# A change to a kernel

A Trainium2 kernel in Tile. Each change is traced through the code before it is run; then its result is given, and at the end why.

## The inputs

From the reference program:

~~~python
kernel_name = 'mk_adj_resnorm_d4_adj_256_a861c8'
~~~

The reference program's inputs, by name, type and shape:

~~~text
x: float32 [128, 64, 256]
adj: float32 [128, 64, 64]
nodemask: float32 [128, 64]
L0_gnn_weight: float32 [5, 256, 256]
L0_gnn_w_ih: float32 [768, 256]
L0_gnn_w_hh: float32 [768, 256]
L0_gnn_b_ih: float32 [768]
L0_gnn_b_hh: float32 [768]
L1_gnn_epsilon: float32 []
L1_gnn_W1: float32 [256, 1024]
L1_gnn_b1: float32 [1024]
L1_gnn_rms_weight: float32 [1024]
L1_gnn_W2: float32 [1024, 256]
L1_gnn_b2: float32 [256]
L3_gnn_W_w: float32 [256, 256]
L3_gnn_W_b: float32 [256]
L3_gnn_a_w: float32 [512]
L3_gnn_a_b: float32 [1]
~~~

## The kernel

This version passes the check below.

~~~python
from collections import deque
from contextlib import ExitStack
import numpy as np
import concourse.bass as bass
import concourse.tile as tile
from concourse import mybir
from concourse.masks import make_identity
from concourse._compat import with_exitstack
F32 = mybir.dt.float32
I32 = mybir.dt.int32
AF = mybir.ActivationFunctionType
OP = mybir.AluOpType
P = 128
LN_EPS = 1e-5
RMS_EPS = 1e-6
MIN_NORM = 1e-15
MAX_ARG = float(np.float32(1 - 1e-7))
MAX_NORM = 1.0 - 0.004
SERIES_BELOW = 0.25
BANKS = 8
class Buf:
    def __init__(self, make, slot=None, bank=False):
        self.make, self.slot, self.bank = make, slot, bank
        self.ap, self.uses, self.left = None, [], 0
    def __getitem__(self, i):
        return self.tile()[i]
    def tile(self):
        if self.ap is None:
            self.ap = self.make()
        return self.ap
class Op:
    __slots__ = ("eng", "us", "run", "stream", "n", "kb", "need", "then", "bufs", "opens", "id", "way")
    def __init__(self, eng, us, run, stream, n, kb):
        self.eng, self.us, self.run, self.stream, self.n, self.kb = eng, us, run, stream, n, kb
        self.need, self.then, self.bufs, self.opens, self.id, self.way = 0, [], (), None, 0, 0.0
class Plan:
    def __init__(self, flow):
        self.flow = flow
        ops = [o for s in flow.streams for o in s]
        self.need = [o.need for o in ops]
        self.at = [0.0] * len(ops)
        self.uses = {}
        self.clock = dict.fromkeys(flow.AHEAD, 0.75)
        self.queues = [{e: deque(o for o in s if o.eng == e) for e in self.clock} for s in flow.streams]
        self.banks = [0.0] * BANKS
        self.left, self.first, self.bus, self.done = len(ops), 0, 0.0, 0.0
        self.lands = [0.0] * flow.TRANSFERS
        self.past, self.order = None, []
    def copy(self):
        c = Plan.__new__(Plan)
        c.flow, c.need, c.at, c.uses = self.flow, self.need.copy(), self.at.copy(), self.uses.copy()
        c.clock, c.banks, c.lands = self.clock.copy(), self.banks.copy(), self.lands.copy()
        c.queues = [{e: d.copy() for e, d in q.items()} if self.first <= s < self.first + 2 * self.flow.WINDOW else q
                    for s, q in enumerate(self.queues)]
        c.left, c.first, c.bus, c.done = self.left, self.first, self.bus, self.done
        c.past, c.order = (self.past, self.order), []
        return c
    def advance(self, until, rank):
        flow, need, at, clock, banks = self.flow, self.need, self.at, self.clock, self.banks
        while self.left and clock["PE"] < until:
            best = None
            for s in range(self.first, min(self.first + flow.WINDOW, len(self.queues))):
                for e, q in self.queues[s].items():
                    opened = False
                    for _, o in zip(range(flow.AHEAD[e]), q):
                        t = max(clock[e], at[o.id])
                        if o.opens is not None:
                            if opened or not banks or need[o.id]:
                                opened = True
                                continue
                            t = max(t, banks[0])
                        elif need[o.id]:
                            continue
                        elif o.kb and e != "POOL":
                            t = max(t, self.lands[0])
                        key = (t, *rank(s, o))
                        if best is None or key < best[0]:
                            best = key, o
            if best is None:
                return False
            t, o = best[0][0], best[1]
            self.queues[o.stream][o.eng].remove(o)
            self.order.append(o)
            end = t + o.us
            clock[o.eng] = end
            if o.eng == "PE":
                self.done += o.us
            if o.opens is not None:
                banks.pop(0)
            for b in o.bufs:
                n = self.uses.get(b, b.left) - 1
                self.uses[b] = n
                if not n:
                    banks.append(end + flow.hop(o.eng, "PE"))
                    banks.sort()
            if o.kb:
                self.bus = max(self.bus, end + flow.DMA[0]) + o.kb / flow.DMA[1]
                end = self.bus + flow.DMA[2]
                if o.eng != "POOL":
                    self.lands = [*self.lands[1:], end]
            for u in o.then:
                need[u.id] -= 1
                at[u.id] = max(at[u.id], end + flow.hop(o.eng, u.eng))
            self.left -= 1
            while self.first < len(self.queues) and not any(self.queues[self.first].values()):
                self.first += 1
        return True
    def bound(self):
        now = self.clock["PE"]
        end = max(now - self.done + self.flow.work, *self.clock.values())
        for q in self.queues[self.first:]:
            for d in q.values():
                if d:
                    end = max(end, max(self.at[d[0].id], now) + d[0].way)
        return end
class Flow:
    AHEAD = {"PE": 32, "DVE": 10, "ACT": 10, "POOL": 4, "SP": 2}
    HOPS = {"from PE": 0.25, "to PE": 0.3, "else": 0.1}
    DMA = (2.0, 330.0, 1.0)
    TRANSFERS = 8
    WINDOW, STRETCH, WIDTH, LAG = 4, 25.0, 8, 40.0
    def __init__(self):
        self.streams, self.slots = [], {}
    def stream(self):
        self.ops = []
        self.streams.append(self.ops)
    def op(self, eng, us, run, w=(), r=(), kb=0):
        o = Op(eng, us, run, len(self.streams) - 1, len(self.ops), kb)
        before = set()
        for accesses, writes in ((r, False), (w, True)):
            for a in accesses:
                b, part = a if isinstance(a, tuple) else (a, None)
                if not b.uses and b.slot is not None:
                    ring = self.slots.setdefault(b.slot[0], deque(maxlen=b.slot[1]))
                    if len(ring) == b.slot[1]:
                        before.update(u[0] for u in ring[0].uses)
                    ring.append(b)
                for u, p, wr in b.uses:
                    if (wr or writes) and (p is None or part is None or p == part):
                        before.add(u)
        before.discard(o)
        touched = set()
        for accesses, writes in ((r, False), (w, True)):
            for a in accesses:
                b, part = a if isinstance(a, tuple) else (a, None)
                if b.bank and not b.uses:
                    o.opens = b
                b.uses.append((o, part, writes))
                if b not in touched:
                    touched.add(b)
                    b.left += 1
        o.bufs = [b for b in touched if b.bank]
        o.need = len(before)
        for u in before:
            u.then.append(o)
        self.ops.append(o)
    def hop(self, e, to):
        if e == to:
            return 0.0
        return self.HOPS["from PE" if e == "PE" else "to PE" if to == "PE" else "else"]
    def ways(self):
        for i, o in enumerate(o for s in self.streams for o in s):
            o.id = i
        path = {}
        for ops in self.streams:
            longest = 0.0
            for o in reversed(ops):
                path[o] = o.us + max((path[u] + self.hop(o.eng, u.eng) for u in o.then if u.stream == o.stream), default=0.0)
                o.way = longest = max(longest, path[o])
        self.work = sum(o.us for ops in self.streams for o in ops if o.eng == "PE")
    def issue(self):
        self.ways()
        ranks = (lambda s, o: (s, o.n), lambda s, o: (s if o.kb else -s, o.n), lambda s, o: (self.LAG * s - o.way, s, o.n))
        plans, until = [Plan(self)], 0.0
        while any(p.left for p in plans):
            until += self.STRETCH
            found = {}
            for p in plans:
                for rank in ranks:
                    c = p.copy()
                    if c.advance(until, rank):
                        found.setdefault((round(c.bound(), 3), c.left), c)
            plans = [found[k] for k in sorted(found)[:self.WIDTH]]
        p, parts = plans[0], []
        past = (p.past, p.order)
        while past is not None:
            parts.append(past[1])
            past = past[0]
        for part in reversed(parts):
            for o in part:
                o.run()
@with_exitstack
def kernel_body(
    ctx: ExitStack,
    tc: tile.TileContext,
    x: bass.AP,
    adj: bass.AP,
    nodemask: bass.AP,
    w_msg: bass.AP,
    w_ih: bass.AP,
    w_hh: bass.AP,
    b_ih: bass.AP,
    b_hh: bass.AP,
    epsilon: bass.AP,
    w1: bass.AP,
    b1: bass.AP,
    rms_w: bass.AP,
    w2: bass.AP,
    b2: bass.AP,
    att_w: bass.AP,
    att_b: bass.AP,
    a_w: bass.AP,
    a_b: bass.AP,
    out: bass.AP,
):
    nc = tc.nc
    B, N, D = x.shape
    L = w_msg.shape[0]
    H = w1.shape[1]
    assert 2 * N == P and D == 2 * P and H % P == 0 and B % 8 == 0
    NB = 4
    G = 2 * NB
    R = NB * P
    KD = D // P
    KH = H // P
    NG = B // G
    NBLK = B // 2
    NF = 3
    HR = R // 2
    const = ctx.enter_context(tc.tile_pool(name="const", bufs=1))
    work = ctx.enter_context(tc.tile_pool(name="work", bufs=1))
    small = ctx.enter_context(tc.tile_pool(name="small", bufs=2))
    psum = ctx.enter_context(tc.tile_pool(name="psum", bufs=BANKS, space=bass.MemoryType.PSUM))
    flow = Flow()
    quads = [slice(t * N, (t + 1) * N) for t in range(2)]
    def fixed(shape, name):
        return Buf(lambda: const.tile(shape, F32, name=name))
    def bank(name):
        return Buf(lambda: psum.tile([P, 512], F32, tag="bank", name=name), bank=True)
    def bufs(tag):
        return 2 if tag == "h" else 1
    def unit(tag, s, name, shape=(P, R), bufs=1):
        t = f"{tag}{s}"
        return Buf(lambda: work.tile(list(shape), F32, tag=t, name=name, bufs=bufs), slot=(t, bufs))
    def matmul(o, lhsT, rhs, k, nk):
        nc.tensor.matmul(o, lhsT, rhs, start=(k == 0), stop=(k == nk - 1))
    def pe(n, run, w, r):
        flow.op("PE", {512: 0.86, 256: 0.435, 257: 0.44, 128: 0.23}.get(n, 0.3), run, w, r)
    def turn(run, w, r):
        flow.op("PE", 0.11, run, w, r)
    def dve(n, run, w, r):
        flow.op("DVE", 0.16 + 0.00105 * n, run, w, r)
    def act(n, run, w, r):
        flow.op("ACT", 0.27 + 0.00077 * n, run, w, r)
    def pool(us, run, w, r=()):
        flow.op("POOL", us, run, w, r)
    x_rows = x.rearrange("(g b t) n d -> g (t n) b d", b=NB, t=2)
    out_rows = out.rearrange("(g b t) n d -> g (t n) b d", b=NB, t=2)
    adj_blocks = adj.rearrange("(g b t) i j -> g t i b j", b=NB, t=2)
    edge = [fixed([P, NB, P], f"edge{s}") for s in range(NF)]
    def blocks_of(t):
        return t.rearrange("p (b d) -> p b d", d=D)
    def tiles_of(t):
        return t.rearrange("p (b n) -> p b n", n=P)
    def over(t, n):
        return t.unsqueeze(1).to_broadcast([P, n, t.shape[-1]])
    loads = {}
    def load(g):
        s = g % NF
        xt = unit("B", s, f"x_{g}", (P, NB, D))
        flow.op("SP", 0.5, lambda: nc.sync.dma_start(xt.tile(), x_rows[g]), [xt], kb=512)
        for t in range(2):
            q = quads[t]
            flow.op("SP", 0.75, lambda q=q, t=t: nc.sync.dma_start(edge[s][q, :, q], adj_blocks[g, t]),
                    [(edge[s], t)], kb=64)
        loads[g] = xt
    flow.stream()
    for s in range(NF):
        nc.vector.memset(edge[s].tile(), 0.0)
    ident_t = const.tile([P, P], F32, name="ident")
    make_identity(nc, ident_t)
    ident = Buf(lambda: ident_t)
    ones = const.tile([P, 1], F32, name="ones")
    nc.vector.memset(ones, 1.0)
    one4 = const.tile([P, NB], F32, name="one4")
    nc.vector.memset(one4, 1.0)
    p_half = const.tile([P, NB], F32, name="p_half")
    nc.vector.memset(p_half, 0.5)
    m_half = const.tile([P, NB], F32, name="m_half")
    nc.vector.memset(m_half, -0.5)
    eps2 = const.tile([P, 2, NB], F32, name="eps2")
    nc.vector.memset(eps2[:, 0, :], LN_EPS)
    nc.vector.memset(eps2[:, 1, :], 0.0)
    pow2 = const.tile([P, 2, NB], F32, name="pow2")
    nc.vector.memset(pow2[:, 0, :], -0.5)
    nc.vector.memset(pow2[:, 1, :], 0.5)
    load(0)
    def gate_w(name):
        return fixed([P, KD, D], name)
    a12, na22, w_hn = gate_w("a12"), gate_w("na22"), gate_w("w_hn")
    a11, s1, s2, s3, s4, w_in = ([gate_w(f"{n}_{l}") for l in range(L)] for n in ("a11", "s1", "s2", "s3", "s4", "w_in"))
    wattT = fixed([P, KD, D + 3], "wattT")
    NV = 3 * KD
    NC = 2 * NV + 2 * KH
    cols = fixed([P, NC], "cols")
    half_b = fixed([P, NV], "half_b")
    nm = fixed([P, NBLK], "nm")
    vecs = fixed([NC, P], "vecs")
    nmr = fixed([NBLK, P], "nmr")
    at = 0
    for v, n in ((b_ih, NV), (b_hh, NV), (b1, KH), (rms_w, KH)):
        flow.op("POOL", 0.55, lambda v=v, n=n, at=at: nc.gpsimd.dma_start(
            vecs[at:at + n, :], v.rearrange("(c p) -> c p", p=P)), [(vecs, at)], kb=3)
        at += n
    flow.op("POOL", 0.55, lambda: nc.gpsimd.dma_start(nmr.tile(), nodemask.rearrange("(k t) n -> k (t n)", t=2)),
            [nmr], kb=32)
    S = NF - 1
    raw_of = {}
    def raw_in(src, eng, tag, i, n):
        q = {"SP": nc.sync, "ACT": nc.scalar}[eng]
        raw = unit(tag, S, f"raw_{src.tensor.name}{i}", (P, n, D), bufs(tag))
        flow.op(eng, 0.6, lambda: q.dma_start(
            raw.tile(), src.rearrange("(c p) d -> p c d", p=P)[:, 4 * i:4 * i + n, :]), [raw], kb=128 * n)
        raw_of[src.tensor.name, i] = raw
    wms = []
    def wm_in(l):
        wm = unit("UVZRU"[l], S - l // 4, f"wm{l}", (P, KD, D))
        flow.op("SP", 0.6, lambda: nc.sync.dma_start(
            wm.tile(), w_msg[l].rearrange("(k p) e -> p k e", p=P)), [wm], kb=256)
        wms.append(wm)
    raw_in(w_hh, "ACT", "h", 0, 4)
    raw_in(w_ih, "ACT", "A", 0, 4)
    raw_in(w_ih, "ACT", "B", 1, 2)
    warm = const.tile([P, NB], F32, name="warm")
    flow.op("ACT", 1.5, lambda: nc.scalar.activation(warm, one4, AF.Tanh))
    ps_x = bank("ps_x")
    for i in range(16):
        pe(128, lambda i=i: nc.tensor.transpose(ps_x[:, i % 4 * P:(i % 4 + 1) * P], ident.tile(), ident.tile()), [ps_x], [ident])
    raw_in(w_hh, "SP", "h", 1, 2)
    wm_in(0)
    load(1)
    for l in range(1, L):
        wm_in(l)
    raw_in(att_w, "SP", "adjT", 0, 2)
    ps_c = bank("ps_cols")
    turn(lambda: nc.tensor.transpose(ps_c[:, :NC], vecs.tile(), ident[:NC, :NC]), [ps_c], [vecs, ident])
    dve(32, lambda: nc.vector.tensor_copy(cols.tile(), ps_c[:, :NC]), [cols], [ps_c])
    ps_n = bank("ps_nm")
    turn(lambda: nc.tensor.transpose(ps_n[:, :NBLK], nmr.tile(), ident[:NBLK, :NBLK]), [ps_n], [nmr, ident])
    dve(32, lambda: nc.vector.tensor_copy(nm.tile(), ps_n[:, :NBLK]), [nm], [ps_n])
    def halves():
        nc.vector.tensor_add(half_b[:, :2 * KD], cols[:, :2 * KD], cols[:, NV:NV + 2 * KD])
        nc.vector.tensor_copy(half_b[:, 2 * KD:], cols[:, NV + 2 * KD:2 * NV])
        nc.vector.tensor_scalar(half_b.tile(), half_b.tile(), 0.5, None, OP.mult)
    dve(300, halves, [half_b], [cols])
    def turned(src, nf, out_of):
        for i in range((nf + 3) // 4):
            n = min(4, nf - 4 * i)
            for k in range(KD):
                ps = bank("ps_w")
                raw = raw_of[src.tensor.name, i]
                for c in range(n):
                    turn(lambda ps=ps, raw=raw, c=c, k=k: nc.tensor.transpose(
                        ps[:, c * P:(c + 1) * P], raw[:, c, k * P:(k + 1) * P], ident.tile()), [ps], [raw, ident])
                out_of(i, k, ps)
    def hh_out(i, k, ps):
        if i == 0:
            dve(256, lambda: nc.vector.tensor_copy(a12[:, k, :], ps[:, :D]), [(a12, k)], [ps])
            dve(256, lambda: nc.vector.tensor_scalar(na22[:, k, :], ps[:, D:], -1.0, None, OP.mult), [(na22, k)], [ps])
        else:
            dve(256, lambda: nc.vector.tensor_copy(w_hn[:, k, :], ps[:, :D]), [(w_hn, k)], [ps])
    wihT = [unit(("agg", "y")[k], S, f"wihT{k}", (P, 3 * D)) for k in range(KD)]
    def ih_out(i, k, ps):
        n = 512 if i == 0 else D
        act(n, lambda: nc.scalar.copy(wihT[k][:, i * 512:i * 512 + n], ps[:, :n]), [(wihT[k], i)], [ps])
    turned(w_hh, 3 * KD, hh_out)
    turned(w_ih, 3 * KD, ih_out)
    for l in range(L):
        ps = bank("ps_wmT")
        for e in range(KD):
            for k in range(KD):
                turn(lambda ps=ps, e=e, k=k, l=l: nc.tensor.transpose(
                    ps[:, (e * KD + k) * P:(e * KD + k + 1) * P], wms[l][:, k, e * P:(e + 1) * P], ident.tile()),
                    [ps], [wms[l], ident])
        wmT = unit("h", S, f"wmT{l}", (P, KD, D), 2)
        dve(512, lambda ps=ps, wmT=wmT: nc.vector.tensor_copy(
            wmT.tile(), ps.tile().rearrange("p (e d) -> p e d", d=D)), [wmT], [ps])
        a21 = unit("AB"[l % 2], S, f"a21_{l}", (P, KD, D))
        for k in range(KD):
            for i, n in ((0, 2 * D), (1, D)):
                ps = bank("ps_wmih")
                for e in range(KD):
                    pe(n, lambda ps=ps, wmT=wmT, e=e, k=k, i=i, n=n: matmul(
                        ps[:, :n], wmT[:, e, k * P:(k + 1) * P], wihT[e][:, i * 512:i * 512 + n], e, KD),
                        [ps], [wmT, (wihT[e], i)])
                for dst, at in (((a11[l], 0), (a21, D)) if i == 0 else ((w_in[l], 0),)):
                    act(256, lambda ps=ps, k=k, dst=dst, at=at: nc.scalar.copy(dst[:, k, :], ps[:, at:at + D]),
                        [(dst, k)], [ps])
        def sums(e, us, l=l, a21=a21):
            v = nc.vector if e == "DVE" else nc.gpsimd
            for o, x0, x1 in ((s1[l], a21, na22), (s2[l], s1[l], a11[l]), (s3[l], a11[l], a21), (s4[l], a12, s2[l])):
                flow.op(e, us, lambda o=o, x0=x0, x1=x1: v.tensor_sub(o.tile(), x0.tile(), x1.tile()), [o], [x0, x1])
        sums("DVE", 0.7) if l == 0 else sums("POOL", 1.32)
    w1s = fixed([P, KD, H], "w1s")
    flow.op("SP", 0.6, lambda: nc.sync.dma_start(w1s.tile(), w1.rearrange("(k p) h -> p k h", p=P)), [w1s], kb=1024)
    w2s = fixed([P, KH, D], "w2s")
    flow.op("SP", 0.6, lambda: nc.sync.dma_start(w2s.tile(), w2.rearrange("(k p) d -> p k d", p=P)), [w2s], kb=1024)
    turned(att_w, KD, lambda i, k, ps: dve(256, lambda: nc.vector.tensor_copy(wattT[:, k, :D], ps[:, :D]),
                                           [(wattT, k)], [ps]))
    def everywhere(v, n, name, more=0):
        t = fixed([P, n + more], name)
        flow.op("POOL", 0.55, lambda: nc.gpsimd.dma_start(
            t[:, :n], bass.AP(tensor=v.tensor, offset=v.offset, ap=[[0, P], [1, n]])), [t], kb=n / 2)
        return t
    eps_c = everywhere(epsilon, 1, "eps_c")
    b2_r = everywhere(b2, D, "b2_r")
    wb_r = everywhere(att_b, D, "wb_r", 3)
    a_r = everywhere(a_w, 2 * D, "a_r")
    ab_c = everywhere(a_b, 1, "ab_c")
    def bih(i):
        return cols[:, i:i + 1]
    def b1c(c):
        return cols[:, 2 * NV + c:2 * NV + c + 1]
    def rmsc(c):
        return cols[:, 2 * NV + KH + c:2 * NV + KH + c + 1]
    junk_d = fixed([P, D], "junk_d")
    junk_a = fixed([P, D], "junk_a")
    pool(0.11, lambda: nc.gpsimd.memset(wattT[:, :, D:D + 1], 0.0), [(wattT, D)])
    pool(0.11, lambda: nc.gpsimd.memset(wb_r[:, D:D + 1], 1.0), [wb_r])
    for i in range(2):
        for o, k in ((wattT[:, 0, :], 0), (wattT[:, 1, :], 1), (wb_r.tile(), None)):
            src = wb_r if k is None else (wattT, k)
            dve(256, lambda o=o, i=i: nc.vector.scalar_tensor_tensor(
                junk_d.tile(), o[:, :D], 1.0, a_r[:, i * D:(i + 1) * D], OP.mult, OP.mult,
                accum_out=o[:, D + 1 + i:D + 2 + i]), [src if k is None else (wattT, (k, i))], [src, a_r])
    def group(g):
        s = g % NF
        def tiny(name, shape=(P, NB), dt=F32):
            t = f"{name}{s}"
            return Buf(lambda: small.tile(list(shape), dt, tag=t, name=f"{name}_{g}"), slot=(t, 2))
        def u(tag, name, shape=(P, R)):
            return unit(tag, s, f"{name}_{g}", shape, bufs(tag))
        def rows(tag, name):
            return u(tag, name, (P, NB, D))
        def half(n):
            return slice(n * HR, (n + 1) * HR)
        def feats_of(dst, src, n):
            ps = bank("ps_T")
            for j in range(2):
                for c in range(KD):
                    turn(lambda j=j, c=c: nc.tensor.transpose(
                        ps[:, c * HR + j * P:c * HR + (j + 1) * P], src[:, 2 * n + j, c * P:(c + 1) * P], ident.tile()),
                        [ps], [(src, 2 * n + j)])
            act(512, lambda: nc.scalar.copy(dst[:, :, half(n)], blocks_of(ps.tile())), [(dst, n)], [ps])
        def rows_of(src, n):
            ps = bank("ps_hr")
            for j in range(2):
                for c in range(KD):
                    turn(lambda j=j, c=c: nc.tensor.transpose(
                        ps[:, j * D + c * P:j * D + (c + 1) * P],
                        src[:, c, (2 * n + j) * P:(2 * n + j + 1) * P], ident.tile()), [ps], [(src, n)])
            return ps
        def aggregate(dst, src, b0, n):
            ps = bank("ps_agg")
            for j in range(2):
                for c in range(KD):
                    pe(128, lambda j=j, c=c: matmul(
                        ps[:, c * HR + j * P:c * HR + (j + 1) * P], src[:, b0 + j, c * P:(c + 1) * P],
                        ed[:, 2 * n + j, :], 0, 1), [ps], [(src, b0 + j), ed])
            act(512, lambda: nc.scalar.copy(dst[:, :, half(n)], blocks_of(ps.tile())), [(dst, n)], [ps])
            return ps
        def product(ps, w, v, first, last, r):
            for c in range(KD):
                for k in range(KD):
                    pe(256, lambda c=c, k=k: nc.tensor.matmul(
                        ps[:, c * HR:(c + 1) * HR], w[:, k, c * P:(c + 1) * P], v(k),
                        start=first and c == k == 0, stop=last and c == k == KD - 1, skip_group_check=True),
                        [ps], [w, r])
        def layer_norm(y, tag, name, norm=None):
            st, mv = tiny("st", (P, NB, 6)), tiny("mv", (P, NB, 2))
            ve, rstd = tiny("ve", (P, 2, NB)), tiny("rstd", (P, 2, NB))
            for b in range(NB):
                dve(256, lambda b=b: nc.vector.bn_stats(st[:, b, :], y[:, b, :]), [(st, b)], [(y, b)])
                dve(4, lambda b=b: nc.vector.bn_aggr(mv[:, b, :], st[:, b, :]), [(mv, b)], [(st, b)])
            m = 2 if norm else 1
            dve(4, lambda: nc.vector.tensor_tensor(
                ve[:, :m, :], over(mv[:, :, 1], m), eps2[:, :m, :], OP.add), [ve], [mv])
            pool(1.1, lambda: nc.gpsimd.tensor_tensor(rstd[:, :m, :], ve[:, :m, :], pow2[:, :m, :], OP.pow), [rstd], [ve])
            if norm:
                dve(4, lambda: nc.vector.scalar_tensor_tensor(
                    norm.tile(), rstd[:, 1, :], float(np.sqrt(D)), rstd[:, 0, :], OP.mult, OP.mult), [norm], [rstd])
            o = rows(tag, f"x_{name}")
            off = tiny("off")
            dve(4, lambda: nc.vector.scalar_tensor_tensor(
                off.tile(), mv[:, :, 0], -1.0, rstd[:, 0, :], OP.mult, OP.mult), [off], [mv, rstd])
            for b in range(NB):
                if b % 2:
                    act(300, lambda b=b: nc.scalar.activation(
                        o[:, b, :], y[:, b, :], AF.Identity, bias=off[:, b:b + 1], scale=rstd[:, 0, b:b + 1]),
                        [(o, b)], [(y, b), off, rstd])
                else:
                    dve(240, lambda b=b: nc.vector.tensor_scalar(
                        o[:, b, :], y[:, b, :], mv[:, b, 0:1], rstd[:, 0, b:b + 1], OP.subtract, OP.mult),
                        [(o, b)], [(y, b), mv, rstd])
            return o
        if g >= 2:
            load(g)
        xt = loads.pop(g)
        ed = edge[s]
        ps = bank("ps_adjT")
        for b in range(NB):
            turn(lambda ps=ps, b=b: nc.tensor.transpose(ps[:, b * P:(b + 1) * P], ed[:, b, :], ident.tile()),
                 [ps], [ed])
        adjT = u("adjT", "adjT", (P, NB, P))
        dve(512, lambda ps=ps: nc.vector.tensor_copy(adjT.tile(), tiles_of(ps.tile())), [adjT], [ps])
        for t in range(2):
            q = quads[t]
            dve(128, lambda q=q: nc.vector.tensor_scalar(ed[q, :, q], ed[q, :, q], 0.0, None, OP.not_equal),
                [(ed, t)], [(ed, t)])
        hT = u("h", "hT", (P, KD, R))
        for n in range(2):
            feats_of(hT, xt, n)
        def gated(l, h):
            agg = u("agg", f"agg{l}", (P, KD, R))
            hr = rows("B", f"hr{l}") if l else xt
            hnb = u("y", f"hnb{l}", (P, KD, R))
            def sides(n):
                if l:
                    ps = rows_of(h, n)
                    act(512, lambda: nc.scalar.copy(hr[:, 2 * n:2 * n + 2, :], blocks_of(ps.tile())),
                        [(hr, 2 * n), (hr, 2 * n + 1)], [ps])
                p_agg = aggregate(agg, hr, 2 * n, n)
                p_hn = bank("p_hn")
                product(p_hn, w_hn, lambda k: h[:, k, half(n)], True, True, (h, n))
                for c in range(KD):
                    act(300, lambda c=c: nc.scalar.activation(
                        hnb[:, c, half(n)], p_hn[:, c * HR:(c + 1) * HR], AF.Identity,
                        bias=half_b[:, 2 * KD + c:2 * KD + c + 1], scale=0.5), [(hnb, (n, c))], [p_hn, half_b])
                return p_agg
            hN = u("h", f"hT{l}", (P, KD, R))
            tA, tB = (u(i, f"t{i}_{l}", (P, 2 * KD, HR)) for i in "AB")
            t1, t2, t3, t4 = (tA, 0), (tA, 1), (tB, 0), (tB, 1)
            a = agg
            def view(t):
                return t[0][:, t[1] * KD:(t[1] + 1) * KD, :]
            def minus(o, x0, x1, r):
                dve(512, lambda: nc.vector.tensor_sub(view(o), x0(), x1()), [o], r)
            def of(t, n):
                return lambda: t[:, :, half(n)]
            def k_of(t, n):
                return lambda k: t[:, k, half(n)]
            def k_view(t):
                return lambda k: t[0][:, t[1] * KD + k, :]
            p1, pu, pv, pw = bank("p_r0"), bank("p_u"), bank("p_v"), bank("p_w")
            p_in = [bank("p_in"), bank("p_in")]
            uu, uz, uv, ur = (u(t, f"{t}_{l}", (P, KD, HR)) for t in ("ZUVR" if l % 2 else "UZVR"))
            def plus(o, ps, x):
                dve(512, lambda: nc.vector.tensor_add(o.tile(), blocks_of(ps.tile()), x.tile()), [o], [ps, x])
            def tanh_half(o, src, i, r):
                for c in range(KD):
                    act(256, lambda c=c: nc.scalar.activation(
                        o[:, c, :], src(c), AF.Tanh, bias=half_b[:, i * KD + c:i * KD + c + 1], scale=0.5),
                        [(o, c)], [r, half_b])
            def inplace(o):
                return lambda c: o[:, c, :]
            def new_n(n, t):
                dve(512, lambda: nc.vector.scalar_tensor_tensor(
                    t.tile(), t.tile(), 1.0, hnb[:, :, half(n)], OP.add, OP.mult), [t], [t, (hnb, (n, 0)), (hnb, (n, 1))])
                dve(512, lambda: nc.vector.tensor_add(t.tile(), blocks_of(p_in[n].tile()), t.tile()), [t], [t, p_in[n]])
                for c in range(KD):
                    act(256, lambda c=c: nc.scalar.activation(t[:, c, :], t[:, c, :], AF.Tanh, bias=bih(2 * KD + c)),
                        [(t, c)], [(t, c), cols])
                dve(512, lambda: nc.vector.tensor_sub(hN[:, :, half(n)], h[:, :, half(n)], t.tile()), [(hN, n)], [(h, n), t])
            def new_state(n, t, z):
                dve(512, lambda: nc.vector.scalar_tensor_tensor(
                    hN[:, :, half(n)], z.tile(), 1.0, hN[:, :, half(n)], OP.add, OP.mult), [(hN, n)], [(hN, n), z])
                dve(512, lambda: nc.vector.scalar_tensor_tensor(
                    hN[:, :, half(n)], hN[:, :, half(n)], 0.5, t.tile(), OP.mult, OP.add), [(hN, n)], [(hN, n), t])
            sides(0)
            product(p1, a11[l], k_of(a, 0), True, False, (a, 0))
            act(420, lambda: nc.scalar.copy(uu.tile(), blocks_of(p1.tile())), [uu], [p1])
            product(p_in[0], w_in[l], k_of(a, 0), True, True, (a, 0))
            product(p1, a12, k_of(h, 0), False, True, (h, 0))
            tanh_half(ur, lambda c: p1[:, c * HR:(c + 1) * HR], 0, p1)
            new_n(0, ur)
            p_a2 = sides(1)
            a2 = lambda: blocks_of(p_a2.tile())
            minus(t1, a2, of(a, 0), [p_a2, (a, 0)])
            minus(t2, of(h, 1), lambda: view(t1), [(h, 1), t1])
            minus(t3, of(h, 1), a2, [(h, 1), p_a2])
            minus(t4, lambda: view(t2), of(h, 0), [t2, (h, 0)])
            product(pu, s2[l], k_view(t2), True, True, t2)
            plus(uu, pu, uu)
            product(pv, s3[l], k_view(t3), True, False, t3)
            plus(uv, pv, uu)
            product(pw, s1[l], k_view(t1), True, False, t1)
            product(pv, na22, k_view(t4), False, True, t4)
            plus(uv, pw, uv)
            plus(uz, pv, uu)
            product(pw, s4[l], k_of(h, 1), False, True, (h, 1))
            tanh_half(uz, inplace(uz), 1, uz)
            new_state(0, ur, uz)
            tanh_half(uv, inplace(uv), 1, uv)
            plus(uu, pw, uu)
            product(p_in[1], w_in[l], k_of(a, 1), True, True, (a, 1))
            tanh_half(uu, inplace(uu), 0, uu)
            new_n(1, uu)
            new_state(1, uu, uv)
            return hN
        for l in range(L):
            hT = gated(l, hT)
        xr = rows("agg", "xr")
        flow.op("SP", 0.5, lambda: nc.sync.dma_start(xr.tile(), x_rows[g]), [xr], kb=512)
        y0 = rows("y", "y0")
        for n in range(2):
            ps = rows_of(hT, n)
            for j in range(2):
                b = 2 * n + j
                blk = g * NB + b
                dve(256, lambda ps=ps, b=b, j=j, blk=blk: nc.vector.scalar_tensor_tensor(
                    y0[:, b, :], ps[:, j * D:(j + 1) * D], nm[:, blk:blk + 1], xr[:, b, :], OP.mult, OP.add),
                    [(y0, b)], [ps, xr, nm])
        for t in range(2):
            q = quads[t]
            dve(256, lambda q=q: nc.vector.scalar_tensor_tensor(
                ed[q, :, q], ident[q, q].unsqueeze(1).to_broadcast([N, NB, N]), eps_c[q], adjT[q, :, q],
                OP.mult, OP.add), [(ed, t)], [eps_c, adjT])
        x1 = layer_norm(y0, "A", "n0")
        aggm = u("agg", "aggm", (P, KD, R))
        for n in range(2):
            aggregate(aggm, x1, 2 * n, n)
        xb = rows("y", "xb")
        pool(2.35, lambda: nc.gpsimd.tensor_tensor(xb.tile(), x1.tile(), over(b2_r.tile(), NB), OP.add), [xb], [x1, b2_r])
        hid = []
        for i, tag in enumerate(("h", "h", "B", "A")):
            t = u(tag, f"hid{i}", (P, KD, R))
            hid += [(t, 0), (t, 1)]
        sqs = u("U", "sqs")
        for c in range(KH):
            ps = bank("ps_hid")
            for k in range(KD):
                pe(512, lambda ps=ps, k=k, c=c: matmul(
                    ps.tile(), w1s[:, k, c * P:(c + 1) * P], aggm[:, k, :], k, KD), [ps], [w1s, aggm])
            hc = hid[c]
            act(512, lambda ps=ps, hc=hc, c=c: nc.scalar.activation(
                hc[0][:, hc[1], :], ps.tile(), AF.Identity, bias=b1c(c)), [hc], [ps, cols])
            sq = u("ZR"[c % 2], f"sq{c}") if c else sqs
            act(512, lambda ps=ps, sq=sq, c=c: nc.scalar.activation(sq.tile(), ps.tile(), AF.Square, bias=b1c(c)),
                [sq], [ps, cols])
            if c:
                dve(512, lambda sq=sq: nc.vector.tensor_add(sqs.tile(), sqs.tile(), sq.tile()), [sqs], [sqs, sq])
        ps = bank("ps_ss")
        for b in range(NB):
            pe(1, lambda ps=ps, b=b: matmul(ps[:, b:b + 1], sqs[:, b * P:(b + 1) * P], ones, 0, 1), [ps], [sqs])
        ms, rms = tiny("ms"), tiny("rms")
        dve(4, lambda ps=ps: nc.vector.tensor_scalar(ms.tile(), ps[:, :NB], 1.0 / H, RMS_EPS, OP.mult, OP.add),
            [ms], [ps])
        pool(1.04, lambda: nc.gpsimd.tensor_tensor(rms.tile(), ms.tile(), m_half, OP.pow), [rms], [ms])
        ps_r = bank("ps_rms")
        for b in range(NB):
            turn(lambda b=b: nc.tensor.transpose(
                ps_r[:, b * P:(b + 1) * P], rms[:, b:b + 1].to_broadcast([P, P]), ident.tile()), [ps_r], [rms])
        for c in range(KH):
            hc = hid[c]
            dve(512, lambda hc=hc, c=c: nc.vector.scalar_tensor_tensor(
                hc[0][:, hc[1], :], hc[0][:, hc[1], :], rmsc(c), ps_r.tile(), OP.mult, OP.mult), [hc], [hc, ps_r, cols])
            th = u("VZR"[c % 3], f"th{c}")
            act(512, lambda hc=hc, th=th: nc.scalar.activation(th.tile(), hc[0][:, hc[1], :], AF.Tanh, scale=0.5),
                [th], [hc])
            dve(512, lambda hc=hc, th=th: nc.vector.scalar_tensor_tensor(
                hc[0][:, hc[1], :], th.tile(), 1.0, hc[0][:, hc[1], :], OP.add, OP.mult), [hc], [hc, th])
        y1 = xb
        for h in range(NB // 2):
            ps = bank("ps_o1")
            for j in range(2):
                b = 2 * h + j
                for k in range(KH):
                    pe(256, lambda ps=ps, b=b, j=j, k=k: matmul(
                        ps[:, j * D:(j + 1) * D], hid[k][0][:, hid[k][1], b * P:(b + 1) * P], w2s[:, k, :], k, KH),
                        [ps], [hid[k], w2s])
            for j in range(2):
                b = 2 * h + j
                dve(256, lambda ps=ps, b=b, j=j: nc.vector.scalar_tensor_tensor(
                    y1[:, b, :], ps[:, j * D:(j + 1) * D], 0.5, xb[:, b, :], OP.mult, OP.add), [(y1, b)], [ps, (xb, b)])
        xn = tiny("n")
        x2 = layer_norm(y1, "A", "n1", xn)
        rn, fac, n2, ser = (tiny(t) for t in ("rn", "fac", "n2", "ser"))
        near = tiny("near", dt=I32)
        dve(4, lambda: nc.vector.scalar_tensor_tensor(xn.tile(), xn.tile(), MIN_NORM, xn.tile(), OP.max, OP.max), [xn], [xn])
        dve(4, lambda: nc.vector.reciprocal(rn.tile(), xn.tile()), [rn], [xn])
        dve(4, lambda: nc.vector.scalar_tensor_tensor(xn.tile(), xn.tile(), MAX_ARG, xn.tile(), OP.min, OP.min), [xn], [xn])
        dve(4, lambda: nc.vector.scalar_tensor_tensor(fac.tile(), xn.tile(), -1.0, one4, OP.mult, OP.add), [fac], [xn])
        dve(4, lambda: nc.vector.reciprocal(fac.tile(), fac.tile()), [fac], [fac])
        dve(4, lambda: nc.vector.scalar_tensor_tensor(fac.tile(), xn.tile(), 1.0, fac.tile(), OP.add, OP.mult),
            [fac], [xn, fac])
        act(2600, lambda: nc.scalar.activation(fac.tile(), fac.tile(), AF.Ln), [fac], [fac])
        def series():
            nc.vector.tensor_mul(n2.tile(), xn.tile(), xn.tile())
            nc.vector.scalar_tensor_tensor(ser.tile(), n2.tile(), 1.0 / 13.0, one4, OP.mult, OP.mult)
            for q in (11, 9, 7, 5, 3):
                nc.vector.scalar_tensor_tensor(ser.tile(), ser.tile(), 1.0 / q, n2.tile(), OP.add, OP.mult)
            nc.vector.tensor_add(ser.tile(), ser.tile(), one4)
            nc.vector.scalar_tensor_tensor(near.tile(), xn.tile(), SERIES_BELOW, one4, OP.is_lt, OP.mult)
        dve(1250, series, [n2, ser, near], [xn])
        dve(4, lambda: nc.vector.scalar_tensor_tensor(fac.tile(), fac.tile(), 0.5, rn.tile(), OP.mult, OP.mult),
            [fac], [fac, rn])
        dve(4, lambda: nc.vector.copy_predicated(fac.tile(), near.tile(), ser.tile()), [fac], [fac, near, ser])
        tan = rows("B", "tan")
        for b in range(NB):
            dve(200, lambda b=b: nc.vector.tensor_scalar(tan[:, b, :], x2[:, b, :], fac[:, b:b + 1], None, OP.mult),
                [(tan, b)], [(x2, b), fac])
        us = tiny("ss")
        sup = [bank("ps_sup") for _ in range(NB // 2)]
        for h in range(NB // 2):
            for j in range(2):
                b = 2 * h + j
                pe(256, lambda b=b, j=j, ps=sup[h]: matmul(
                    ps[:, j * D:(j + 1) * D], adjT[:, b, :], tan[:, b, :], 0, 1), [sup[h]], [adjT, (tan, b)])
            for j in range(2):
                b = 2 * h + j
                act(450, lambda b=b, j=j, ps=sup[h]: nc.scalar.activation(
                    junk_a.tile(), ps[:, j * D:(j + 1) * D], AF.Square, accum_out=us[:, b:b + 1]),
                    [(us, b)], [sup[h]])
        un, unb, th, urn = tiny("n"), tiny("n2"), tiny("th"), tiny("rn")
        pool(1.04, lambda: nc.gpsimd.tensor_tensor(un.tile(), us.tile(), p_half, OP.pow), [un], [us])
        dve(4, lambda: nc.vector.scalar_tensor_tensor(unb.tile(), un.tile(), MIN_NORM, un.tile(), OP.max, OP.max), [unb], [un])
        act(64, lambda: nc.scalar.activation(th.tile(), unb.tile(), AF.Tanh), [th], [unb])
        def onto_ball():
            nc.vector.tensor_mul(th.tile(), th.tile(), urn.tile())
            nc.vector.tensor_mul(un.tile(), th.tile(), un.tile())
            nc.vector.scalar_tensor_tensor(un.tile(), un.tile(), MIN_NORM, un.tile(), OP.max, OP.max)
            nc.vector.reciprocal(un.tile(), un.tile())
            nc.vector.scalar_tensor_tensor(un.tile(), un.tile(), MAX_NORM, one4, OP.mult, OP.min)
            nc.vector.tensor_mul(th.tile(), th.tile(), un.tile())
        dve(4, lambda: nc.vector.reciprocal(urn.tile(), unb.tile()), [urn], [unb])
        dve(800, onto_ball, [th, un], [th, un, urn])
        y2 = rows("y", "y2")
        for b in range(NB):
            dve(256, lambda b=b, ps=sup[b // 2]: nc.vector.scalar_tensor_tensor(
                y2[:, b, :], ps[:, (b % 2) * D:(b % 2 + 1) * D], th[:, b:b + 1], x2[:, b, :], OP.mult, OP.add),
                [(y2, b)], [sup[b // 2], th, (x2, b)])
        x3 = layer_norm(y2, "B", "n2")
        x3T = u("agg", "x3T", (P, KD, R))
        for n in range(2):
            feats_of(x3T, x3, n)
        ho = u("h", "ho", (P, NB, D + 3))
        for b in range(NB):
            ps = bank("ps_a")
            for k in range(KD):
                pe(256, lambda ps=ps, b=b, k=k: matmul(
                    ps[:, :D + 3], x3T[:, k, b * P:(b + 1) * P], wattT[:, k, :], k, KD), [ps], [(x3T, b // 2), wattT])
            dve(256, lambda ps=ps, b=b: nc.vector.tensor_add(ho[:, b, :], ps[:, :D + 3], wb_r.tile()),
                [(ho, b)], [ps, wb_r])
        ps_e = bank("ps_e")
        for b in range(NB):
            turn(lambda b=b: nc.tensor.transpose(
                ps_e[:, b * P:(b + 1) * P], ho[:, b, D + 1:D + 2].to_broadcast([P, P]), ident.tile()), [ps_e], [(ho, b)])
        lg = u("U", "lg", (P, NB, N))
        for t in range(2):
            q = quads[t]
            dve(256, lambda q=q: nc.vector.tensor_tensor(
                lg[q], tiles_of(ps_e.tile())[q, :, q], ho[q, :, D + 2].unsqueeze(2).to_broadcast([N, NB, N]), OP.add),
                [(lg, t)], [ps_e, ho])
        act(256, lambda: nc.scalar.activation(lg.tile(), lg.tile(), AF.Exp, bias=ab_c.tile()), [lg], [lg, ab_c])
        for t in range(2):
            q = quads[t]
            dve(256, lambda q=q: nc.vector.tensor_mul(ed[q, :, q], lg[q], adjT[q, :, q]), [(ed, t)], [lg, adjT])
        y3 = rows("y", "y3")
        rd = tiny("rd")
        for b in range(NB):
            ps = bank("ps_att")
            pe(257, lambda ps=ps, b=b: matmul(ps[:, :D + 1], ed[:, b, :], ho[:, b, :D + 1], 0, 1),
               [ps], [ed, (ho, b)])
            dve(4, lambda ps=ps, b=b: nc.vector.reciprocal(rd[:, b:b + 1], ps[:, D:D + 1]), [(rd, b)], [ps])
            dve(256, lambda ps=ps, b=b: nc.vector.scalar_tensor_tensor(
                y3[:, b, :], ps[:, :D], rd[:, b:b + 1], x3[:, b, :], OP.mult, OP.add),
                [(y3, b)], [ps, (rd, b), (x3, b)])
        o = layer_norm(y3, "A", "n3")
        flow.op("SP", 0.1, lambda: nc.sync.dma_start(out_rows[g], o.tile()), (), [o])
    for g in range(NG):
        flow.stream()
        group(g)
    flow.issue()
_INS = ['x', 'adj', 'nodemask', 'L0_gnn_weight', 'L0_gnn_w_ih', 'L0_gnn_w_hh', 'L0_gnn_b_ih', 'L0_gnn_b_hh',
        'L1_gnn_epsilon', 'L1_gnn_W1', 'L1_gnn_b1', 'L1_gnn_rms_weight', 'L1_gnn_W2', 'L1_gnn_b2',
        'L3_gnn_W_w', 'L3_gnn_W_b', 'L3_gnn_a_w', 'L3_gnn_a_b']
_OUTS = [((128, 64, 256), 'float32')]
def kernel(**inputs):
    import numpy as _np
    import concourse.bacc as _bacc
    import concourse.tile as _tile
    from concourse import mybir as _mybir
    from concourse.bass_utils import run_bass_kernel_spmd as _run
    nc = _bacc.Bacc("TRN2", target_bir_lowering=False, num_devices=1)
    arrays, args = {}, []
    for name in _INS:
        a = _np.ascontiguousarray(inputs[name])
        if a.ndim == 0:
            a = a.reshape(1)
        arrays[f"in_{name}_dram"] = a
        args.append(nc.dram_tensor(f"in_{name}_dram", a.shape, _mybir.dt.from_np(a.dtype), kind="ExternalInput").ap())
    for i, (shape, dtype) in enumerate(_OUTS):
        dt = _mybir.dt.from_np(_np.dtype(dtype))
        args.append(nc.dram_tensor(f"out_{i}_dram", shape, dt, kind="ExternalOutput").ap())
    with _tile.TileContext(nc) as tc:
        kernel_body(tc, *args)
    r = _run(nc, [arrays], core_ids=[0])
    got = tuple(r.results[0][f"out_{i}_dram"] for i in range(len(_OUTS)))
    return got[0]
~~~

## The check

Each version is built for the chip and then run in the instruction-level simulator with its race detector on. The run must end, and the outputs must be finite and agree with the reference within bounds. A version can fail by a data race, a semaphore race, a deadlock, NaN or inf, wrong values, a read of memory that it has not written, or a refusal by the build. The simulator fills memory that was never written with NaN and refuses most reads of bytes that still belong to an earlier tile. Tile gives a tile its slot at its first write; tiles of one tag take their slots in the order in which the code first writes them, while other ready work may be reordered; a deadlock over slots is found when the kernel is built. The race detector takes semaphore waits and drains, with what follows from them, as order. Queue order serves between TensorE's matmuls and transposes, except in the row-tile case below; on another engine it does not order a compute instruction's write after an earlier compute instruction's read, whatever the distance. It also counts as data races, when nothing orders them, two engines on one PSUM bank and 32-partition quadrant, reads included; two matmuls from different row tiles of one tiling mode into one bank and quadrant; and two Pool instructions in which different Q7 cores both read or both write the same 16 partitions, the cores being counted from each operand's start partition. A wait on an engine's compute instruction covers its earlier compute instructions. Most reads of SBUF or PSUM bytes last written under another tensor's name are refused, padding included.

## Change 1, to the kernel above

~~~diff
--- before.py
+++ after.py
@@ -21,7 +21,7 @@
 class Buf:
     def __init__(self, make, slot=None, bank=False):
         self.make, self.slot, self.bank = make, slot, bank
-        self.ap, self.uses, self.left = None, [], 0
+        self.ap, self.uses, self.left, self.after = None, [], 0, ()
     def __getitem__(self, i):
         return self.tile()[i]
     def tile(self):
@@ -119,8 +119,9 @@
     DMA = (2.0, 330.0, 1.0)
     TRANSFERS = 8
     WINDOW, STRETCH, WIDTH, LAG = 4, 25.0, 8, 40.0
-    def __init__(self):
-        self.streams, self.slots = [], {}
+    BEHIND = mybir.DependencyInfo(mybir.DependencyClass.NoSync, mybir.DependencyReason.DATA)
+    def __init__(self, tc):
+        self.tc, self.streams, self.slots = tc, [], {}
     def stream(self):
         self.ops = []
         self.streams.append(self.ops)
@@ -133,8 +134,10 @@
                 if not b.uses and b.slot is not None:
                     ring = self.slots.setdefault(b.slot[0], deque(maxlen=b.slot[1]))
                     if len(ring) == b.slot[1]:
-                        before.update(u[0] for u in ring[0].uses)
+                        b.after = {u[0] for u in ring[0].uses}
                     ring.append(b)
+                if writes:
+                    before.update(b.after)
                 for u, p, wr in b.uses:
                     if (wr or writes) and (p is None or part is None or p == part):
                         before.add(u)
@@ -186,9 +189,14 @@
         while past is not None:
             parts.append(past[1])
             past = past[0]
+        last = {}
         for part in reversed(parts):
             for o in part:
-                o.run()
+                made = o.run()
+                for i in made if isinstance(made, list) else [made]:
+                    if o.eng in last:
+                        self.tc.add_manual_dep(i.ins, last[o.eng].ins.name, self.BEHIND, reason="the plan's order")
+                    last[o.eng] = i
 @with_exitstack
 def kernel_body(
     ctx: ExitStack,
@@ -231,7 +239,7 @@
     work = ctx.enter_context(tc.tile_pool(name="work", bufs=1))
     small = ctx.enter_context(tc.tile_pool(name="small", bufs=2))
     psum = ctx.enter_context(tc.tile_pool(name="psum", bufs=BANKS, space=bass.MemoryType.PSUM))
-    flow = Flow()
+    flow = Flow(tc)
     quads = [slice(t * N, (t + 1) * N) for t in range(2)]
     def fixed(shape, name):
         return Buf(lambda: const.tile(shape, F32, name=name))
@@ -243,7 +251,7 @@
         t = f"{tag}{s}"
         return Buf(lambda: work.tile(list(shape), F32, tag=t, name=name, bufs=bufs), slot=(t, bufs))
     def matmul(o, lhsT, rhs, k, nk):
-        nc.tensor.matmul(o, lhsT, rhs, start=(k == 0), stop=(k == nk - 1))
+        return nc.tensor.matmul(o, lhsT, rhs, start=(k == 0), stop=(k == nk - 1))
     def pe(n, run, w, r):
         flow.op("PE", {512: 0.86, 256: 0.435, 257: 0.44, 128: 0.23}.get(n, 0.3), run, w, r)
     def turn(run, w, r):
@@ -349,9 +357,9 @@
     turn(lambda: nc.tensor.transpose(ps_n[:, :NBLK], nmr.tile(), ident[:NBLK, :NBLK]), [ps_n], [nmr, ident])
     dve(32, lambda: nc.vector.tensor_copy(nm.tile(), ps_n[:, :NBLK]), [nm], [ps_n])
     def halves():
-        nc.vector.tensor_add(half_b[:, :2 * KD], cols[:, :2 * KD], cols[:, NV:NV + 2 * KD])
-        nc.vector.tensor_copy(half_b[:, 2 * KD:], cols[:, NV + 2 * KD:2 * NV])
-        nc.vector.tensor_scalar(half_b.tile(), half_b.tile(), 0.5, None, OP.mult)
+        return [nc.vector.tensor_add(half_b[:, :2 * KD], cols[:, :2 * KD], cols[:, NV:NV + 2 * KD]),
+                nc.vector.tensor_copy(half_b[:, 2 * KD:], cols[:, NV + 2 * KD:2 * NV]),
+                nc.vector.tensor_scalar(half_b.tile(), half_b.tile(), 0.5, None, OP.mult)]
     dve(300, halves, [half_b], [cols])
     def turned(src, nf, out_of):
         for i in range((nf + 3) // 4):
@@ -695,12 +703,14 @@
             [fac], [xn, fac])
         act(2600, lambda: nc.scalar.activation(fac.tile(), fac.tile(), AF.Ln), [fac], [fac])
         def series():
-            nc.vector.tensor_mul(n2.tile(), xn.tile(), xn.tile())
-            nc.vector.scalar_tensor_tensor(ser.tile(), n2.tile(), 1.0 / 13.0, one4, OP.mult, OP.mult)
-            for q in (11, 9, 7, 5, 3):
-                nc.vector.scalar_tensor_tensor(ser.tile(), ser.tile(), 1.0 / q, n2.tile(), OP.add, OP.mult)
-            nc.vector.tensor_add(ser.tile(), ser.tile(), one4)
-            nc.vector.scalar_tensor_tensor(near.tile(), xn.tile(), SERIES_BELOW, one4, OP.is_lt, OP.mult)
+            v = nc.vector
+            return [
+                v.tensor_mul(n2.tile(), xn.tile(), xn.tile()),
+                v.scalar_tensor_tensor(ser.tile(), n2.tile(), 1.0 / 13.0, one4, OP.mult, OP.mult),
+                *(v.scalar_tensor_tensor(ser.tile(), ser.tile(), 1.0 / q, n2.tile(), OP.add, OP.mult)
+                  for q in (11, 9, 7, 5, 3)),
+                v.tensor_add(ser.tile(), ser.tile(), one4),
+                v.scalar_tensor_tensor(near.tile(), xn.tile(), SERIES_BELOW, one4, OP.is_lt, OP.mult)]
         dve(1250, series, [n2, ser, near], [xn])
         dve(4, lambda: nc.vector.scalar_tensor_tensor(fac.tile(), fac.tile(), 0.5, rn.tile(), OP.mult, OP.mult),
             [fac], [fac, rn])
@@ -726,12 +736,14 @@
         dve(4, lambda: nc.vector.scalar_tensor_tensor(unb.tile(), un.tile(), MIN_NORM, un.tile(), OP.max, OP.max), [unb], [un])
         act(64, lambda: nc.scalar.activation(th.tile(), unb.tile(), AF.Tanh), [th], [unb])
         def onto_ball():
-            nc.vector.tensor_mul(th.tile(), th.tile(), urn.tile())
-            nc.vector.tensor_mul(un.tile(), th.tile(), un.tile())
-            nc.vector.scalar_tensor_tensor(un.tile(), un.tile(), MIN_NORM, un.tile(), OP.max, OP.max)
-            nc.vector.reciprocal(un.tile(), un.tile())
-            nc.vector.scalar_tensor_tensor(un.tile(), un.tile(), MAX_NORM, one4, OP.mult, OP.min)
-            nc.vector.tensor_mul(th.tile(), th.tile(), un.tile())
+            v = nc.vector
+            return [
+                v.tensor_mul(th.tile(), th.tile(), urn.tile()),
+                v.tensor_mul(un.tile(), th.tile(), un.tile()),
+                v.scalar_tensor_tensor(un.tile(), un.tile(), MIN_NORM, un.tile(), OP.max, OP.max),
+                v.reciprocal(un.tile(), un.tile()),
+                v.scalar_tensor_tensor(un.tile(), un.tile(), MAX_NORM, one4, OP.mult, OP.min),
+                v.tensor_mul(th.tile(), th.tile(), un.tile())]
         dve(4, lambda: nc.vector.reciprocal(urn.tile(), unb.tile()), [urn], [unb])
         dve(800, onto_ball, [th, un], [th, un, urn])
         y2 = rows("y", "y2")
~~~

### Trace

1. The diff, hunk by hunk.
 - `Buf.__init__`: new field `after`, starting as `()`.
 - `Flow`: a class constant `BEHIND` (NoSync, DATA), and `tc` kept on the object.
 - `Flow.op`: uses of the slot's previous holder go into `b.after`, and every writer of `b` takes them as predecessors. Formerly only the first traced op took them. Touches slots of `work` and `small`.
 - `issue`: each instruction gets a manual edge to the previous one of the same engine in the plan.
 - `Flow(tc)`; `matmul` returns its instruction.
 - `halves`, `series`, `onto_ball`: same instructions, collected into lists.
 No shape, index, tag, bank count or explicit semaphore is altered.

2. Does the slot hunk lose an edge? Take `xt` of group 3, tag `B0`, ring length 1. Its first op is the DMA `[xt]`, a write. `ring[0]` is the last `B0` tile of group 0, `x_n2`. Reads run first in the loop, then writes, so `not b.uses` holds in the write pass, `b.after` is filled, and `before.update(b.after)` runs in the same trip. The old edges are all there for a first op that writes. A first op that only reads would drop the edge, so the candidates matter: `hr`, `agg`, `hnb`, `hN`, `tA`, `uu`, `st`, `mv`, `ve`, `off` and `lg` all appear first in a write list. Closed.

3. What is gained? Take `hN` at layer 0, with parts `(hN, 0)` and `(hN, 1)`. Formerly the part-1 writer could be planned before the part-0 writer, with no edge to the old holder. Now `if writes: before.update(b.after)` gives both the edge. In the planned order no write to a tile precedes any use of the tile whose place it takes.

4. Can `b.after` be filled too early, missing a later use of the old tile? For `tB` at layer 0 the old holder of `B` is `xt`, used last by `aggregate` in `sides(1)`. `minus(t3, ...)` comes after `p_a2 = sides(1)` in the text, so the set is complete. `tA` is first accessed by `t1`, also after it. `load(g)` stands at the start of group g, after group g-3 was wholly traced. These sets are collected at the same moment as before the change.

5. Can a two-slot ring deadlock? Tag `h`, `bufs=2`: tiles b0, b1, b2, b3. b2's writes follow all uses of b0, and b3's follow all uses of b1. If b3 is planned before b2, b1 is already finished and its slot is free; b2 later finds b0's. Two live tiles at most. `hid0` and `hid1` are such a pair: each waits for one of the last two states. Slots come from a free pool, in the order of first writes, so the planned order always finds one.

6. Banks. The plan starts with `[0.0] * BANKS`, eight, pops one at each `o.opens`, and returns one only when the last of `b.left` uses is placed. No bank tile has parts, so each later write follows the opener through `b.uses`. At most eight bank tiles live at any point of the order, equal to `bufs=BANKS`.

7. Can the new chains close a cycle? Each edge goes from `i.ins` to `last[o.eng].ins.name`, made earlier. Data edges also go from later to earlier instructions, and by steps 3, 5 and 6 each slot wait points at uses emitted earlier. All edges point backwards along a single total order. First trips: the first PE transpose has no `last`; the second points at the first; across the `for part in reversed(parts)` boundary `last` persists, as it is set outside the loop. The last output DMA points at the preceding SP instruction. No cycle follows.

8. Argument direction: `add_manual_dep(from_inst, to_inst.name, ...)`. `issue_after` is described as an edge to the given instruction from those behind it, so `from` is the later one. That fits `i.ins` and `last.ins.name`. Classes and the `reason` keyword match the documented form.

9. Could `made` be None, making `None.ins` fail? The ops' lambdas are expressions around builder calls: `tensor_copy`, `activation`, `dma_start`, `transpose`, `tensor_tensor`, `memset`, `copy_predicated`. Those through `matmul` return it now, `product` calls `nc.tensor.matmul` directly, `sums` ends in `v.tensor_sub`, and the three multi-instruction functions return lists. In `series` the starred generator unpacks five instructions in place, after the first `ser` write and before the `tensor_add`, so order holds. Whether every builder returns an object with `.ins` is not printed.

10. Does NoSync order weaken real waits? The Trainium skill's VectorE page says queue order and the DRAIN do not make a same-engine read-after-write safe. `tensor_mul(n2)` followed by the reader of `n2` in `series` needs a wait. That wait comes from Tile's access tracking, which the diff leaves alone; the manual edge is an additional one. How a pair holding both kinds is merged is not printed, and no printed line removes the data edge.

11. Can the planner stall with its added edges? `advance` returns False when nothing is ready, and if every plan fails `plans[0]` has no element. Openers are taken in trace order within a stream. Streams g and g+3 share slots, but the later one's transposes read `ed` and `xt`, whose loads follow group g's last uses of them, so it cannot fill banks early. Three ranks and eight kept plans remain. No stall is found.

12. Values: the same arithmetic on the same tiles, with the accumulation order inside each bank held by `[ps]` write edges. `p_r0` opens with `first`, then the `a12` part follows without it. No other group enters that bank.

13. Weighing. No fault was established. The riskiest point is the strict per-engine chain, which can turn a plan out of step with slot releases into a deadlock. `before.update(b.after)` on every write, with the bank count of step 6, closes it. A residue is the builder's handling of a pair with both NoSync and data edges, and the unseen return values. The forecast is a pass.

Verdict before the run: it passes the check (chance of passing: 82 in 100).

### Result

The version passed the check. It also gave the right result on a Trainium2 chip.

## Why change 1 passed

A near version deadlocked:

~~~text
DeadlockException: Deadlock detected!
Tile hnb0_13_12141 (needed by I-12142, InstActivation from kernel.py::542) is waiting for a slot of tag 'y1' of pool 'work' (bufs=1); all of that tag's slots are held by y3_10_12042.
If the tiles on a line above must be live at the same time, raise bufs= for their tag or give some of them another tag.
  line 815, in kernel: with _tile.TileContext(nc) as tc:
~~~

From that version to this one:

~~~diff
--- before.py
+++ after.py
@@ -22,5 +22,5 @@
     def __init__(self, make, slot=None, bank=False):
         self.make, self.slot, self.bank = make, slot, bank
-        self.ap, self.uses, self.left = None, [], 0
+        self.ap, self.uses, self.left, self.after = None, [], 0, ()
     def __getitem__(self, i):
         return self.tile()[i]
@@ -135,6 +135,8 @@
                     ring = self.slots.setdefault(b.slot[0], deque(maxlen=b.slot[1]))
                     if len(ring) == b.slot[1]:
-                        before.update(u[0] for u in ring[0].uses)
+                        b.after = {u[0] for u in ring[0].uses}
                     ring.append(b)
+                if writes:
+                    before.update(b.after)
                 for u, p, wr in b.uses:
                     if (wr or writes) and (p is None or part is None or p == part):
~~~

The weakest place is a tile written in parts. `hnb` is written by four separate activations, `(hnb, (n, c))`. In the near version only the first traced one, (0, 0), took `before.update(u[0] for u in ring[0].uses)`. The plan could therefore place another part, such as (0, 1), ahead of the last uses of the old holder.

The near version's message fits: `hnb0_13`, needed by an `InstActivation`, waits for `y1` of `bufs=1`, held by `y3_10`. Group 13 has s = 1, as group 10 has.

The differing lines do not touch the per-engine chain of `add_manual_dep`, so the near version has it. A remaining use of `y3_10`, likely an odd-b `layer_norm` activation, was chained behind the `hnb` activation, which needed that slot. The message does not name that use.

Now `b.after` is stored and `before.update(b.after)` runs for every write, so each part of `hnb` follows all uses of `y3_10`. The kernel before the change had the same first-op-only edge but no chain. Tile could run other ready work there, which likely protected it.

The deciding rule comes from the message and the code: a fixed queue order must not put a write of a slot's next tile before the old tile's uses.

The trace in hindsight. Step 3 decided it: "the part-1 writer could be planned before the part-0 writer" is the near version's fault.

Step 1 is false in "every writer of `b` takes them". The first op of `hr` lists two parts, `(hr, 2 * n), (hr, 2 * n + 1)`. On the second, `b.uses` is still empty and `ring[0]` is already `hr`, so `b.after` becomes an empty set. The writer for n = 1 gets no slot edge. Step 13's "on every write" repeats this. It stays harmless: that writer needs `(h, 1)`, which follows both `tB` products through `plus(uz, pv, uu)` and the later write of `uu`.

Step 11 is false in "Openers are taken in trace order within a stream". `advance` sets `opened` only when an opener is blocked, so of two ready openers the later one is taken first if its `t` is smaller. Only an opener that still has unplaced predecessors holds back those after it. The build found a complete plan all the same.

The pass settles the return values of step 9, the argument order of step 8 and the mixed edges of step 10 for this build; those rested on builder lines not printed.

To carry over. When a planned order is fixed with per-engine edges, check that every partial write of a tile in a reused slot, not only its first traced one, follows all uses of the old holder. Check also a first op that lists the tile twice.
